# Second SAGE layer: the per-edge-slot means move from the Vector engine to the Scalar engine

A Trainium2 kernel in raw Bass, reviewed for correctness before it was run.

## The reference

~~~python
import numpy as np
import jax
import jax.numpy as jnp
def _softmax(x, axis=-1):
    return jax.nn.softmax(x, axis=axis)
def _gelu(x):
    return jax.nn.gelu(x, approximate=True)
def _silu(x):
    return jax.nn.silu(x)
def _sigmoid(x):
    return jax.nn.sigmoid(x)
def _layernorm(x, axis=-1, eps=1e-05):
    m = jnp.mean(x, axis=axis, keepdims=True)
    v = jnp.var(x, axis=axis, keepdims=True)
    return (x - m) / jnp.sqrt(v + eps)
def _scatter_add(tgt, idx, src, axis=0):
    return tgt.at[idx].add(src)
def _segment_sum(src, seg, n):
    return jax.ops.segment_sum(src, seg, n)
kernel_name = 'mk_gnn_resnorm_d4_gnn_r32_29faef'
def setup_inputs(seed: int=0):
    np.random.seed(seed)
    _w = jnp.asarray
    def _rec_inputs():
        import jax
        import jax.numpy as jnp
        _gk = jax.random.key(seed)
        x = -0.000202 + 1 * jax.random.normal(jax.random.fold_in(_gk, 1), (50000, 128), jnp.float32)
        src = jax.random.randint(jax.random.fold_in(_gk, 2), (25000,), 0, 50000, jnp.int32)
        dst = jnp.minimum((50000 * jax.random.uniform(jax.random.fold_in(_gk, 3), (25000,)) ** 2.0).astype(jnp.int32), 49999)
        _o = jnp.argsort(dst, stable=True)
        src = src[_o]
        dst = dst[_o]
        edge_attr_64 = -9.77346e-05 + 0.999888 * jax.random.normal(jax.random.fold_in(_gk, 12), (25000, 64), jnp.float32)
        return (x, src, dst, edge_attr_64)
    x, src, dst, edge_attr_64 = _rec_inputs()
    def _L0_gnn_setup():
        import jax, jax.numpy as jnp
        import numpy as np
        N_NODES = 50000
        N_EDGES = 25000
        H = 128
        B = 64
        NEG_SLOPE = 0.01
        key = jax.random.key(seed)
        k1, k2, k3, k4, k5 = jax.random.split(key, 5)
        feat = jax.random.normal(k1, (N_NODES, H), dtype=jnp.float32)
        gdf_feat = jax.random.normal(k2, (N_EDGES, B), dtype=jnp.float32)
        W = jax.random.normal(k3, (H, 2 * H + B), dtype=jnp.float32) * 0.05
        b = jnp.zeros((H,), dtype=jnp.float32)
        src = jax.random.randint(k4, (N_EDGES,), 0, N_NODES, dtype=jnp.int64)
        dst = jax.random.randint(k5, (N_EDGES,), 0, N_NODES, dtype=jnp.int64)
        return {'feat': feat, 'gdf_feat': gdf_feat, 'W': W, 'b': b, 'src': src, 'dst': dst}
    _L0_gnn_all = _L0_gnn_setup()
    _L0_gnn_in = {k: v for k, v in _L0_gnn_all.items() if k in ('W', 'b')}
    del _L0_gnn_all
    def _L1_gnn_setup():
        import jax, jax.numpy as jnp
        import numpy as np
        N_NODES = 50000
        N_EDGES = 50000
        F_IN = 128
        UNITS = 128
        LEAKY_SLOPE = 0.2
        key = jax.random.key(seed)
        k1, k2, k3, k4 = jax.random.split(key, 4)
        node_states = jax.random.normal(k1, (N_NODES, F_IN), dtype=jnp.float32)
        edges = jax.random.randint(k2, (N_EDGES, 2), 0, N_NODES, dtype=jnp.int32)
        kernel = jax.random.normal(k3, (F_IN, UNITS), dtype=jnp.float32) * (1.0 / np.sqrt(F_IN))
        kernel_attention = jax.random.normal(k4, (2 * UNITS, 1), dtype=jnp.float32) * (1.0 / np.sqrt(2 * UNITS))
        return {'node_states': node_states, 'edges': edges, 'kernel': kernel, 'kernel_attention': kernel_attention}
    _L1_gnn_all = _L1_gnn_setup()
    _L1_gnn_in = {k: v for k, v in _L1_gnn_all.items() if k in ('kernel', 'kernel_attention')}
    del _L1_gnn_all
    def _L2_gnn_setup():
        import jax, jax.numpy as jnp
        import numpy as np
        N_NODES = 50000
        N_EDGES = 25000
        IN_F = 128
        HID = 128
        OUT_F = 128
        def _mean_aggr(x, src, dst, n):
            s = jax.ops.segment_sum(x[src], dst, num_segments=n)
            cnt = jax.ops.segment_sum(jnp.ones((src.shape[0],), x.dtype), dst, num_segments=n)
            return s / jnp.maximum(cnt, 1.0)[:, None]
        def _sage(x, src, dst, Wl, b, Wr):
            m = _mean_aggr(x, src, dst, x.shape[0])
            return m @ Wl.T + b + x @ Wr.T
        key = jax.random.key(seed)
        ks = jax.random.split(key, 8)
        x = jax.random.normal(ks[0], (N_NODES, IN_F), dtype=jnp.float32)
        edge_index = jax.random.randint(ks[1], (2, N_EDGES), 0, N_NODES, dtype=jnp.int64)
        s1 = 1.0 / np.sqrt(IN_F)
        s2 = 1.0 / np.sqrt(HID)
        return {'x': x, 'edge_index': edge_index, 'layer': 0, 'W1l': jax.random.uniform(ks[2], (HID, IN_F), jnp.float32, -s1, s1), 'b1': jnp.zeros((HID,), jnp.float32), 'W1r': jax.random.uniform(ks[3], (HID, IN_F), jnp.float32, -s1, s1), 'W2l': jax.random.uniform(ks[4], (OUT_F, HID), jnp.float32, -s2, s2), 'b2': jnp.zeros((OUT_F,), jnp.float32), 'W2r': jax.random.uniform(ks[5], (OUT_F, HID), jnp.float32, -s2, s2)}
    _L2_gnn_all = _L2_gnn_setup()
    _L2_gnn_in = {k: v for k, v in _L2_gnn_all.items() if k in ('W1l', 'b1', 'W1r', 'W2l', 'b2', 'W2r')}
    del _L2_gnn_all
    def _L3_gnn_setup():
        import jax, jax.numpy as jnp
        import numpy as np
        import math
        N_NODES = 625
        N_EDGES = 20000
        IN_F = 128
        HID = 32
        HEADS = 4
        OUT_F = 128
        EPS = 1e-05
        def _gat_forward(x, edge_index, qw, kw, ln_gamma, ln_beta, out_w, out_b):
            n = x.shape[0]
            row, col = (edge_index[0], edge_index[1])
            scale = jnp.float32(math.sqrt(HID))
            Q = jnp.einsum('nf,hfd->hnd', x, qw)
            K = jnp.einsum('nf,hfd->hnd', x, kw)
            Qr = Q[:, row]
            alpha = jnp.einsum('hed,hed->he', Qr, K[:, col]) / scale
            seg_max = jax.vmap(lambda a: jax.ops.segment_max(a, col, num_segments=n))(alpha)
            a = jnp.exp(alpha - seg_max[:, col])
            denom = jax.vmap(lambda e: jax.ops.segment_sum(e, col, num_segments=n))(a)
            a = a / denom[:, col]
            msg = Qr * a[..., None]
            agg = jax.vmap(lambda m: jax.ops.segment_sum(m, col, num_segments=n))(msg)
            h = jnp.transpose(agg, (1, 0, 2)).reshape(n, HEADS * HID)
            mu = jnp.mean(h, axis=-1, keepdims=True)
            var = jnp.mean((h - mu) ** 2, axis=-1, keepdims=True)
            h = (h - mu) / jnp.sqrt(var + EPS) * ln_gamma + ln_beta
            h = h * jax.nn.sigmoid(h)
            return h @ out_w + out_b
        key = jax.random.key(seed)
        ks = jax.random.split(key, 8)
        s_in = 1.0 / math.sqrt(IN_F)
        s_cat = 1.0 / math.sqrt(HID * HEADS)
        x = jax.random.normal(ks[0], (N_NODES, IN_F), dtype=jnp.float32)
        edge_index = jax.random.randint(ks[1], (2, N_EDGES), 0, N_NODES, dtype=jnp.int32)
        qw = jax.random.uniform(ks[2], (HEADS, IN_F, HID), jnp.float32, -s_in, s_in)
        kw = jax.random.uniform(ks[3], (HEADS, IN_F, HID), jnp.float32, -s_in, s_in)
        ln_gamma = jnp.ones((HID * HEADS,), jnp.float32)
        ln_beta = jnp.zeros((HID * HEADS,), jnp.float32)
        out_w = jax.random.uniform(ks[4], (HID * HEADS, OUT_F), jnp.float32, -s_cat, s_cat)
        out_b = jax.random.uniform(ks[5], (OUT_F,), jnp.float32, -s_cat, s_cat)
        return {'x': x, 'edge_index': edge_index, 'qw': qw, 'kw': kw, 'ln_gamma': ln_gamma, 'ln_beta': ln_beta, 'out_w': out_w, 'out_b': out_b}
    _L3_gnn_all = _L3_gnn_setup()
    _L3_gnn_in = {k: v for k, v in _L3_gnn_all.items() if k in ('qw', 'kw', 'ln_gamma', 'ln_beta', 'out_w', 'out_b')}
    del _L3_gnn_all
    return {'x': x, 'src': src, 'dst': dst, 'edge_attr_64': edge_attr_64, 'L0_gnn_W': _L0_gnn_in['W'], 'L0_gnn_b': _L0_gnn_in['b'], 'L1_gnn_kernel': _L1_gnn_in['kernel'], 'L1_gnn_kernel_attention': _L1_gnn_in['kernel_attention'], 'L2_gnn_W1l': _L2_gnn_in['W1l'], 'L2_gnn_b1': _L2_gnn_in['b1'], 'L2_gnn_W1r': _L2_gnn_in['W1r'], 'L2_gnn_W2l': _L2_gnn_in['W2l'], 'L2_gnn_b2': _L2_gnn_in['b2'], 'L2_gnn_W2r': _L2_gnn_in['W2r'], 'L3_gnn_qw': _L3_gnn_in['qw'], 'L3_gnn_kw': _L3_gnn_in['kw'], 'L3_gnn_ln_gamma': _L3_gnn_in['ln_gamma'], 'L3_gnn_ln_beta': _L3_gnn_in['ln_beta'], 'L3_gnn_out_w': _L3_gnn_in['out_w'], 'L3_gnn_out_b': _L3_gnn_in['out_b']}
def reference(x, src, dst, edge_attr_64, L0_gnn_W, L0_gnn_b, L1_gnn_kernel, L1_gnn_kernel_attention, L2_gnn_W1l, L2_gnn_b1, L2_gnn_W1r, L2_gnn_W2l, L2_gnn_b2, L2_gnn_W2r, L3_gnn_qw, L3_gnn_kw, L3_gnn_ln_gamma, L3_gnn_ln_beta, L3_gnn_out_w, L3_gnn_out_b):
    import jax
    import jax.numpy as jnp
    def _L0_gnn_ref(feat, gdf_feat, W, b, src, dst):
        import jax, jax.numpy as jnp
        import numpy as np
        N_NODES = 50000
        N_EDGES = 25000
        H = 128
        B = 64
        NEG_SLOPE = 0.01
        n_nodes = feat.shape[0]
        z = jnp.concatenate([feat[src], feat[dst], gdf_feat], axis=-1)
        z = z @ W.T + b
        msg = jax.nn.sigmoid(z) * jnp.where(z > 0, z, NEG_SLOPE * z)
        return jax.ops.segment_sum(msg, dst, num_segments=n_nodes)
    def _L1_gnn_ref(node_states, edges, kernel, kernel_attention):
        import jax, jax.numpy as jnp
        import numpy as np
        N_NODES = 50000
        N_EDGES = 50000
        F_IN = 128
        UNITS = 128
        LEAKY_SLOPE = 0.2
        n_nodes = node_states.shape[0]
        units = kernel.shape[1]
        dst = edges[:, 0]
        src = edges[:, 1]
        h = jnp.matmul(node_states, kernel)
        a_dst = kernel_attention[:units, 0]
        a_src = kernel_attention[units:, 0]
        score_dst = jnp.matmul(h, a_dst)
        score_src = jnp.matmul(h, a_src)
        scores = jax.nn.leaky_relu(score_dst[dst] + score_src[src], negative_slope=LEAKY_SLOPE)
        scores = jnp.exp(jnp.clip(scores, -2.0, 2.0))
        scores_sum = jax.ops.segment_sum(scores, dst, num_segments=n_nodes)
        attention_norm = scores / scores_sum[dst]
        out = jax.ops.segment_sum(h[src] * attention_norm[:, None], dst, num_segments=n_nodes)
        return out
    def _L2_gnn_ref(x, edge_index, layer, W1l, b1, W1r, W2l, b2, W2r):
        import jax, jax.numpy as jnp
        import numpy as np
        N_NODES = 50000
        N_EDGES = 25000
        IN_F = 128
        HID = 128
        OUT_F = 128
        def _mean_aggr(x, src, dst, n):
            s = jax.ops.segment_sum(x[src], dst, num_segments=n)
            cnt = jax.ops.segment_sum(jnp.ones((src.shape[0],), x.dtype), dst, num_segments=n)
            return s / jnp.maximum(cnt, 1.0)[:, None]
        def _sage(x, src, dst, Wl, b, Wr):
            m = _mean_aggr(x, src, dst, x.shape[0])
            return m @ Wl.T + b + x @ Wr.T
        src, dst = (edge_index[0], edge_index[1])
        h = jax.nn.relu(_sage(x, src, dst, W1l, b1, W1r))
        out = _sage(h, src, dst, W2l, b2, W2r)
        return out
    def _L3_gnn_ref(x, edge_index, qw, kw, ln_gamma, ln_beta, out_w, out_b):
        import jax, jax.numpy as jnp
        import numpy as np
        import math
        N_NODES = 625
        N_EDGES = 20000
        IN_F = 128
        HID = 32
        HEADS = 4
        OUT_F = 128
        EPS = 1e-05
        def _gat_forward(x, edge_index, qw, kw, ln_gamma, ln_beta, out_w, out_b):
            n = x.shape[0]
            row, col = (edge_index[0], edge_index[1])
            scale = jnp.float32(math.sqrt(HID))
            Q = jnp.einsum('nf,hfd->hnd', x, qw)
            K = jnp.einsum('nf,hfd->hnd', x, kw)
            Qr = Q[:, row]
            alpha = jnp.einsum('hed,hed->he', Qr, K[:, col]) / scale
            seg_max = jax.vmap(lambda a: jax.ops.segment_max(a, col, num_segments=n))(alpha)
            a = jnp.exp(alpha - seg_max[:, col])
            denom = jax.vmap(lambda e: jax.ops.segment_sum(e, col, num_segments=n))(a)
            a = a / denom[:, col]
            msg = Qr * a[..., None]
            agg = jax.vmap(lambda m: jax.ops.segment_sum(m, col, num_segments=n))(msg)
            h = jnp.transpose(agg, (1, 0, 2)).reshape(n, HEADS * HID)
            mu = jnp.mean(h, axis=-1, keepdims=True)
            var = jnp.mean((h - mu) ** 2, axis=-1, keepdims=True)
            h = (h - mu) / jnp.sqrt(var + EPS) * ln_gamma + ln_beta
            h = h * jax.nn.sigmoid(h)
            return h @ out_w + out_b
        return _gat_forward(x, edge_index, qw, kw, ln_gamma, ln_beta, out_w, out_b)
    edge_index = jnp.stack([src, dst])
    edge_index_t = jnp.stack([src, dst], axis=1)
    x = _layernorm(x + _L0_gnn_ref(x, edge_attr_64, L0_gnn_W, L0_gnn_b, src, dst), axis=-1)
    x = _layernorm(x + _L1_gnn_ref(x, edge_index_t, L1_gnn_kernel, L1_gnn_kernel_attention), axis=-1)
    x = _layernorm(x + _L2_gnn_ref(x, edge_index, 0, L2_gnn_W1l, L2_gnn_b1, L2_gnn_W1r, L2_gnn_W2l, L2_gnn_b2, L2_gnn_W2r), axis=-1)
    x = _layernorm(x + _L3_gnn_ref(x, edge_index, L3_gnn_qw, L3_gnn_kw, L3_gnn_ln_gamma, L3_gnn_ln_beta, L3_gnn_out_w, L3_gnn_out_b), axis=-1)
    return x
_drawn_inputs = setup_inputs
def setup_inputs(seed=0):
    import zlib
    import numpy as np
    out = dict(_drawn_inputs(seed))
    spreads = {'L0_gnn_b': (0.0, 0.1),
     'L2_gnn_b1': (0.0, 0.1),
     'L2_gnn_b2': (0.0, 0.1),
     'L3_gnn_ln_gamma': (1.0, 0.2),
     'L3_gnn_ln_beta': (0.0, 0.288)}
    factors = {'L3_gnn_kw': 3.931}
    for name, (base, spread) in spreads.items():
        noise = np.random.default_rng([zlib.crc32(name.encode()), seed]).standard_normal(out[name].shape)
        drawn = base * np.exp(spread * noise) if base else spread * noise
        out[name] = jnp.asarray(drawn.astype(out[name].dtype))
    for name, factor in factors.items():
        out[name] = (out[name] * factor).astype(out[name].dtype)
    return out
~~~

## The kernel before

This version passed the check below.

Parts that the change does not touch are left out, as marked.

~~~python
import concourse.bass as bass
from concourse import mybir
from contextlib import ExitStack
P = 128
F = 128
FE = 64
N_NODES = 50000
N_EDGES = 25000
T = 196
FULL_P = N_EDGES // T
LAST_T = N_EDGES - FULL_P * T
SLOTS = P * T
J = 4
STEPS = T // J
DJ = 8
DENSE_FULL = N_NODES // (P * DJ)
TAIL_P = (N_NODES - DENSE_FULL * P * DJ) // DJ
DENSE_STEPS = DENSE_FULL + 1
WJ = 7
WIDE_STEPS = T // WJ
TAIL_PARTS = ((0, TAIL_P // 16 * 16), (TAIL_P // 16 * 16, TAIL_P))
HEADS, HID = 4, 32
EPS = 1e-5
FAR = 1 << 20
PAD_NODE = 65535
PAD_SOURCE = N_NODES + P - 1
LOW = 1e30
STEEP = 32.0
TIE = 11.0 / 128
TIE_PART = 0.0040701
HALF_UP = 1.5 * (1 << 23)
# ... lines 32 to 46 left out
class Signal:
    def __init__(self, sem, base, per):
        self.sem, self.base, self.per = sem, base, per
    def at(self, steps):
# ... lines 51 to 67 left out
def wait_done(eng, signal, g):
    eng.wait_ge(signal.sem, signal.per * g.index() + (signal.base + signal.per))
def wait_part(eng, signal, g, part):
    eng.wait_ge(signal.sem, signal.per * g.index() + (signal.base + part))
def wait_free(eng, signal, g):
    if not g.first_use():
        eng.wait_ge(signal.sem, signal.per * g.index() + (signal.base - signal.per))
    elif signal.base:
        eng.wait_ge(signal.sem, signal.base)
def wait_free4(eng, signal, g):
# ... lines 78 to 80 left out
    else:
        eng.wait_ge(signal.sem, 4 * signal.per * g.of4 + (signal.base + signal.per * (g.q - 3)))
def wait_previous(eng, signal, g):
    if not (isinstance(g.k, int) and g.index() == 0 and signal.base == 0):
        eng.wait_ge(signal.sem, signal.per * g.index() + signal.base)
def wait_landed(eng, ring, g):
    if ring.dense and is_tail(g):
# ... lines 88 to 96 left out
def settle(eng):
    eng.nop(nofuse=True)
def pipeline(eng, looped, stages, per=2):
    longest = max(lag for lag, _, _ in stages)
    def at(s):
# ... lines 102 to 117 left out
def unrolled(eng, *stages):
    for s in range(max(lag for lag, _ in stages) + STEPS):
        for lag, stage in stages:
            if 0 <= s - lag < STEPS:
                stage(step(s - lag))
def edges(*stages):
    return [(lag, stage, STEPS) for lag, stage in stages]
def wide_edges(*stages):
# ... lines 126 to 130 left out
def gnn_program(nc, x, src, dst, edge_attr, w0, b0, w_gat, att, w1l, b1, w1r, w2l, b2, w2r,
# ... lines 132 to 135 left out
    ALU = mybir.AluOpType
    ACT = mybir.ActivationFunctionType
    AX = mybir.AxisListType.X
    ctx = ExitStack()
    with ctx:
        def sb(name, shape, dt=fp32):
            return ctx.enter_context(nc.sbuf_tensor(name, shape, dt))
        def sem(name):
            return ctx.enter_context(nc.semaphore(name))
# ... lines 145 to 148 left out
        def table(name, rows):
            return nc.dram_tensor(name, (rows, F), fp32, kind="Internal").ap()
# ... lines 151 to 154 left out
        ACC_W = F + HEADS
        gat_sums = nc.dram_tensor("gat_sums", (DENSE_STEPS * P * DJ + J * P, ACC_W), fp32, kind="Internal").ap()
        acc_dump = nc.dram_tensor("acc_dump", (SLOTS, ACC_W), fp32, kind="Internal").ap()
        ea_last = nc.dram_tensor("ea_last", (T, FE), fp32, kind="Internal").ap()
        src_line = nc.dram_tensor("src_line", (T * P,), fp32, kind="Internal").ap()
# ... lines 160 to 206 left out
        FIX_VAR = 2 * T + DENSE_STEPS * DJ
# ... lines 208 to 269 left out
        NORM = {k: (sb(f"{k}_stats", [P, 2, n, 3]), sb(f"{k}_root", [P, 2, n]),
# ... lines 271 to 283 left out
        ps = [[ctx.enter_context(nc.psum_tensor(f"ps{i}{b}", [P, J * F], fp32)) for b in range(2)] for i in range(4)]
# ... lines 285 to 296 left out
        PER = {"accd": J, "ended": J, "spread": J, "dpe": 2, "dact": 2}
        def norm(k, inverted=True):
            return [f"{k}_{n}" for n in ("bn", "ve", "rt", "nm")] + [f"{k}_rc"] * inverted
        LAYERS = {
# ... lines 301 to 348 left out
        LAYER_NO = {n: i for i, n in enumerate(("msg", "sage1", "sage2", "att2"))}
        EARLY_EXP = 4 * WJ
        FIX_OWN_AT, FIX_IN_AT = (16, 32, 64, 80), (16, 16, 32, 48)
        FIX, LAST_B = Step(STEPS // 2, STEPS % 2), (STEPS - 1) % 2
        WIDE_FIX, WIDE_LAST_B = Step(WIDE_STEPS // 2, WIDE_STEPS % 2), (WIDE_STEPS - 1) % 2
# ... lines 354 to 372 left out
        def _(sp):
# ... lines 374 to 413 left out
            def dump_and_store(L, tab):
                def dump(g):
                    wait_done(sp, L["accd"], g)
                    sp.dma_start(acc_rows(g), acc[:, g.b, :, :]).then_inc(L["dumped"].sems[g.b], 16)
                def store(g):
                    wait_done(sp, L["newd"], g)
# ... lines 420 to 433 left out
            D = flow["nodes1"]
# ... lines 435 to 440 left out
            L = flow["msg"]
# ... lines 442 to 462 left out
            L = flow["gat"]
            wait_all(sp, flow["msg"]["stored"])
            sp.wait_ge(fix_out_sem, 16 * 1)
            def load_own_back(L, tab, to):
# ... lines 467 to 476 left out
            L, D = flow["x2"], flow["nodes2"]
# ... lines 478 to 495 left out
            L, D = flow["sage1"], flow["nodes3"]
# ... lines 497 to 503 left out
            L = flow["sage2"]
# ... lines 505 to 513 left out
            L, D = flow["att1"], flow["nodes4"]
            wait_all(sp, flow["nodes3"]["n_out"])
            wait_all(sp, flow["sage2"]["stored"])
            sp.wait_ge(fix_out_sem, 16 * 3)
            def store_q(g):
# ... lines 519 to 522 left out
            L = flow["att2"]
            wait_all(sp, flow["att1"]["stored"])
            def load_q(g):
                wait_free(sp, L["msgd"], g)
                sp.dma_start(node_in[:, g.b, 0:WJ, :], wide_rows(q_rows, F, g)).then_inc(L["qin"].sems[g.b], 16)
            def dump_wide(g):
# ... lines 529 to 537 left out
        def _(pool):
# ... lines 539 to 583 left out
            def fix_gather(L, idx, *owns):
# ... lines 585 to 594 left out
                return n
            def fix_scatter(L, tab, idx, rows, n, out_ring="stored", made=new_rows[:, FIX.b, 0, :], steps=STEPS):
                wait_all(pool, L[out_ring])
                pool.wait_ge(L["newd"].sem, L["newd"].at(steps + 1))
# ... lines 599 to 603 left out
            L = flow["msg"]
# ... lines 605 to 614 left out
            G = flow["gat"]
            wait_all(pool, flow["nodes1"]["n_zero"])
            pool.wait_ge(dummies_zero, 16)
            def add_sums(g):
                wait_done(pool, G["cp_b"], g)
                wait_done(pool, G["rep2"], g)
                if not (isinstance(g.k, int) and g.index() == 0):
                    pool.wait_ge(G["added"].sem, G["added"].per * g.index())
                settle(pool)
                for j in range(J):
# ... lines 625 to 628 left out
            L = flow["x2"]
# ... lines 630 to 638 left out
            L = flow["sage1"]
# ... lines 640 to 645 left out
            L = flow["sage2"]
# ... lines 647 to 650 left out
            L = flow["att1"]
# ... lines 652 to 655 left out
            L = flow["att2"]
# ... lines 657 to 671 left out
        def _(pe):
# ... lines 673 to 701 left out
            def open_rows(L, times, used):
                pe.wait_ge(L["newd"].sem, L["newd"].at(STEPS + 1))
                if used:
                    pe.wait_ge(used.sem, used.at(STEPS + 1))
                te.matmul(ps[1][0][:, 0:F], back_carry[:, :], new_rows[:, FIX.b, 0, :], start=True, stop=True).then_inc(opened, 1)
                pe.wait_ge(opened, times)
            def carry(L, width, used, steps=STEPS, last=acc[:, LAST_B, J - 1, :]):
                pe.wait_ge(L["accd"].sem, L["accd"].at(steps))
                pe.wait_ge(used.sem, used.at(steps))
                te.matmul(ps[0][0][:, 0:width], sum_carry[:, :], last[:, 0:width],
                          start=True, stop=True).then_inc(carried, 1)
            L = flow["msg"]
# ... lines 714 to 751 left out
            L = flow["gat"]
# ... lines 753 to 790 left out
            D = flow["nodes2"]
# ... lines 792 to 826 left out
            L = flow["sage1"]
            def sage_transpose(g, jn=J):
                wait_done(pe, L["msgd"], g)
                transpose_step(L, g, 0, msg, "tr_a", "cp_a", jn)
                if g is FIX:
                    pe.wait_ge(fix_own_in, FIX_OWN_AT[LAYER_NO["sage1" if L is flow["sage1"] else "sage2"]])
                    transpose_tiles(L, g, 1, fix_own[:, 0:1, :], "tr_b", "cp_b", jn)
                else:
# ... lines 835 to 855 left out
            L = flow["sage2"]
# ... lines 857 to 872 left out
            L = flow["att1"]
# ... lines 874 to 896 left out
            L = flow["att2"]
            pe.wait_ge(max_at, 3)
            def att_back_transpose(g, jn=WJ):
                wait_done(pe, L["msg0"], g)
                wait_free(pe, L["cp_a"], g)
                for j in range(jn):
                    last = te.transpose(ps[g.b][j // J][:, j % J * F:(j % J + 1) * F], node_out[:, g.b, j, :], ident[:, :])
                last.then_inc(L["tr_a"].sem, 1)
            def att_project(g, jn=WJ):
                wait_done(pe, L["cp_a"], g)
# ... lines 907 to 921 left out
        def _(act):
            sc = nc.scalar
            act.wait_ge(cols_in, 16 * 5)
            sc.activation(sbeta_col, beta_col, ACT.Silu).then_inc(act_prep, 1)
            def roots(L, k):
                def root(g, jn=None):
                    pn, jn = dense_p(g) if k == "n" else P, jn or (J if k == "e" else DJ)
                    wait_done(act, L[f"{k}_ve"], g)
                    at = NORM[k][1][0:pn, g.b, 0:jn]
                    sc.activation(at, at, ACT.Sqrt).then_inc(L[f"{k}_rt"].sem, 1)
                return root
            def normed_rows(L, k, rows, to, made, out_ring=None, used=(), root_of=None):
# ... lines 934 to 946 left out
            def copy_out(L, g, bank, to, produced, copied, free, jn=J):
                wait_done(act, L[produced], g)
                wait_free(act, L[free], g)
                sc.activation(to[:, g.b, 0:jn * F], ps[bank][g.b][:, 0:jn * F], ACT.Copy).then_inc(L[copied].sem, 1)
            L = flow["msg"]
            def copy_ends(g):
                copy_out(L, g, 0, t_a, "tr_a", "cp_a", "mm")
                copy_out(L, g, 1, t_b, "tr_b", "cp_b", "mm")
                wait_done(act, L["tr_e"], g)
                sc.activation(t_e[0:FE, g.b, :], ps[2][0][0:FE, :], ACT.Copy).then_inc(L["cp_e"].sem, 1)
            def silu_messages(g):
                wait_done(act, L["mm"], g)
                wait_free(act, L["msgd"], g)
                sc.activation(gate[:, g.b, :, :].rearrange("p j f -> p (j f)"), ps[3][g.b][:, :], ACT.Silu)\
                    .then_inc(L["sig"].sem, 1)
            def count_past(h):
                def make(g):
# ... lines 964 to 966 left out
                    for i in range(2):
                        j, at = 2 * h + i, i * (T + 1)
                        sc.activation(gaps[:, g.b, j, 0:T], ps[2][1][:, at:at + T], ACT.Tanh, bias=one_of(srcb, g, j), scale=-STEEP,
                                      accum_out=hit4[:, g.b, j:j + 1])
                    sc.activation(hit4[:, g.b, J + 2 * h:J + 2 * h + 2], ps[2][1][:, T:2 * T + 2:T + 1], ACT.Copy).then_inc(L["dact"].sem, 1)
                return make
            def x1_rows(g, jn=J):
# ... lines 974 to 982 left out
            act.wait_ge(var_made, 1)
            sc.activation(spreads[:, :], spreads[:, :], ACT.Sqrt).then_inc(std_made, 1)
            L = flow["gat"]
            def exp_scores(g):
                wait_done(act, L["e2"], g)
                wait_free(act, L["wgt"], g)
                wait_free(act, L["w_lo"], g)
                sc.activation(edge4[:, g.b, 4, :], edge4[:, g.b, 3, :], ACT.Exp).then_inc(L["expd"].sem, 1)
            def gat_copy_sums(g):
                wait_done(act, L["mm"], g)
                wait_free(act, L["mm2"], g)
                sc.activation(t_c[:, g.b, :], ps[2][g.b][:, :], ACT.Copy).then_inc(L["cp_a"].sem, 1)
            def gat_copy_projected(g):
                wait_free4(act, L["added"], g)
# ... lines 997 to 1000 left out
            def same_to_bf16(g):
# ... lines 1002 to 1006 left out
                last.then_inc(L["same_bf"].sem, 1)
            pipeline(act, STEPS, edges((1, exp_scores), (3, gat_copy_projected), (2, same_to_bf16), (2, gat_copy_sums)), per=4)
            L, D = flow["x2"], flow["nodes2"]
            banks = [(h, slice(h * J * F, (h + 1) * J * F)) for h in range(2)]
            def nodes_copy_x2t(g):
                wait_done(act, D["x2tp"], g)
                wait_free(act, D["h1p"], g)
                for h, c in banks:
                    last = sc.activation(node_x2t[:, g.b, c], ps[0][h][:, :], ACT.Copy)
                last.then_inc(D["x2tc"].sem, 1)
            def nodes_relu(g):
                wait_done(act, D["h1p"], g)
                wait_free(act, D["h1tp"], g)
                for h, c in banks:
                    last = sc.activation(node_h1t[:, g.b, c], ps[1][h][:, :], ACT.Relu, bias=b1_col)
                last.then_inc(D["h1tc"].sem, 1)
            def nodes_copy_h1(g):
                pn = dense_p(g)
                wait_done(act, D["h1tp"], g)
                wait_drained(act, D["n_h1"], g)
                for h, _ in banks:
                    last = sc.activation(node_h1[0:pn, g.b, h * J:(h + 1) * J, :].rearrange("p j f -> p (j f)"),
                                         ps[2][h][0:pn, :], ACT.Copy)
                last.then_inc(D["h1c"].sem, 1)
            pipeline(act, DENSE_FULL, [
                nodes(3, nodes_copy_x2t), nodes(4, nodes_copy_h1), nodes(3, nodes_relu),
                nodes(2, normed_rows(D, "n", node_in, node_out, "n_row", "n_out", ("x2tp", "y")))]
                + edges((2, normed_rows(L, "e", pre, new_rows, "newd", "stored")))
                + [nodes(1, roots(D, "n"))] + edges((1, roots(L, "e"))))
            L = flow["sage1"]
            def sage_copies(g, jn=J):
                copy_out(L, g, 0, t_a, "tr_a", "cp_a", "mm", jn)
                copy_out(L, g, 1, t_b, "tr_b", "cp_b", "mm", jn)
            def sage_relu(g, jn=J):
                wait_done(act, L["mm"], g)
                wait_free(act, L["mm2"], g)
                sc.activation(t_c[:, g.b, 0:jn * F], ps[2][g.b][:, 0:jn * F], ACT.Relu, bias=b1_col).then_inc(L["cp_c"].sem, 1)
            def h1_rows(g, jn=J):
                wait_done(act, L["mm2"], g)
                wait_drained(act, L["stored"], g)
                sc.activation(new_rows[:, g.b, 0:jn, :].rearrange("p j f -> p (j f)"), ps[3][g.b][:, 0:jn * F], ACT.Copy)\
                    .then_inc(L["newd"].sem, 1)
            D = flow["nodes3"]
            pipeline(act, DENSE_FULL, [nodes(1, roots(D, "n"))] + edges((2, h1_rows))
                     + [nodes(1, normed_rows(D, "n", node_in, node_out, "n_row", "n_out"))]
                     + edges((1, sage_relu), (0, sage_copies)))
            sage_copies(FIX, 1)
            sage_relu(FIX, 1)
            h1_rows(FIX, 1)
            L = flow["sage2"]
            new_x3, root = normed_rows(L, "e", pre, new_rows, "newd", "stored"), roots(L, "e")
            pipeline(act, STEPS, edges((3, new_x3), (2, root), (0, sage_copies)))
            sage_copies(FIX, 1)
            root(FIX, 1)
            new_x3(FIX, 1)
            L, D = flow["att1"], flow["nodes4"]
            def att_copies(g):
                copy_out(L, g, 0, t_a, "tr_a", "cp_a", "mm")
                copy_out(L, g, 1, t_b, "tr_b", "cp_b", "mm2")
            def queries_keys_out(g):
                wait_done(act, L["mm"], g)
                wait_drained(act, L["stored"], g)
                wait_free(act, L["pre"], g)
                if g.first_use():
                    act.wait_ge(opened, 4)
                sc.activation(new_rows[:, g.b, :, :].rearrange("p j f -> p (j f)"), ps[2][g.b][:, :], ACT.Copy)\
                    .then_inc(L["newd"].sem, 1)
                wait_done(act, L["mm2"], g)
                sc.activation(gate[:, g.b, :, :].rearrange("p j f -> p (j f)"), ps[3][g.b][:, :], ACT.Copy,
                              scale=float(HID) ** -0.5).then_inc(L["cp_c"].sem, 1)
            pipeline(act, DENSE_FULL, [nodes(1, roots(D, "n")), nodes(1, normed_rows(D, "n", node_in, node_out, "n_row", "n_out"))]
                     + edges((1, queries_keys_out), (0, att_copies)))
            for i, (lo, hi) in enumerate(((0, EARLY_EXP), (EARLY_EXP, T))):
                act.wait_ge(max_at, 3 + i)
                sc.activation(alpha[:, lo:hi, :].rearrange("p t h -> p (t h)"), tmp_a[:, lo:hi, :].rearrange("p t h -> p (t h)"),
                              ACT.Exp).then_inc(exp_made, 1)
            L = flow["att2"]
            wait_all(act, flow["nodes4"]["n_out"])
            def silu(g, jn=WJ):
                wait_done(act, L["tr_a"], g)
                wait_free(act, L["mm"], g)
                for lo in range(0, jn, J):
                    n = min(J, jn - lo) * F
                    last = sc.activation(wide_t[g.b][:, lo * F:lo * F + n], ps[g.b][lo // J][:, 0:n], ACT.Silu,
                                         bias=beta_col, scale=gamma_col)
                last.then_inc(L["cp_a"].sem, 1)
            normed_tiles = normed_rows(L, "n", node_h1, node_out, "msg0", None, ("tr_a",))
            new_x4_tiles = normed_rows(L, "a", node_y, wide_new, "newd", "scattered")
            def normed(g, jn=WJ):
                normed_tiles(g, jn)
            def new_x4(g, jn=WJ):
                new_x4_tiles(g, jn)
            att_root, x4_root = roots(L, "n"), roots(L, "a")
            pipeline(act, WIDE_STEPS, wide_edges((3, x4_root), (1, att_root), (3, new_x4), (1, normed), (1, silu)))
            att_root(WIDE_FIX, 1)
            normed(WIDE_FIX, 1)
# ... lines 1103 to 1106 left out
        def _(dve):
# ... lines 1108 to 1178 left out
            def stats(L, k, g, rows, pn, n):
# ... lines 1180 to 1183 left out
                last.then_inc(L[f"{k}_bn"].sem, 1)
            def variances(L, k, g, pn, n, root):
                wait_done(dve, L[f"{k}_bn"], g)
                v.tensor_scalar(root[0:pn, 0:n], NORM[k][0][0:pn, g.b, 0:n, 2], 1.0 / F, EPS, ALU.mult, ALU.add).then_inc(L[f"{k}_ve"].sem, 1)
            def moments(*works):
                for L, k, g, rows, pn, n in works:
                    stats(L, k, g, rows, pn, n)
                for L, k, g, rows, pn, n in works:
                    variances(L, k, g, pn, n, NORM[k][1][:, g.b, :])
            def shift_of(L, k, g, pn, n, root):
                v.scalar_tensor_tensor(NORM[k][2][0:pn, g.b, 0:n], NORM[k][0][0:pn, g.b, 0:n, 1], -1.0, root, ALU.mult, ALU.mult)\
                    .then_inc(L[f"{k}_nm"].sem, 1)
            def canon_only(L, g, at, n):
                v.tensor_tensor(at, at, fours(canon, g) if g is not FIX else ones[:, 0:n], ALU.mult).then_inc(L["e_cn"].sem, 1)
                wait_done(dve, L["e_cn"], g)
            def shifts(L, k, only_canon=False):
                def make(g, jn=None):
                    pn, jn = dense_p(g) if k == "n" else P, jn or (J if k == "e" else DJ)
                    at = NORM[k][1][0:pn, g.b, 0:jn]
                    wait_done(dve, L[f"{k}_rt"], g)
                    v.reciprocal(at, at).then_inc(L[f"{k}_rc"].sem, 1)
                    wait_done(dve, L[f"{k}_rc"], g)
                    if only_canon:
# ... lines 1207 to 1225 left out
            def running_sums(L, g, rows, width, rows4=None):
                for j in range(J):
                    running_sum(L, j, rows, width, rows4)(g)
            def fix_sums(L, width, times, to=acc[:, FIX.b, 0, :], tiles=J):
                n = LAYER_NO[next(k for k in flow if flow[k] is L)]
                dve.wait_ge(fix_in, FIX_IN_AT[n])
# ... lines 1232 to 1235 left out
            L = flow["msg"]
            def message_sums(g):
                wait_done(dve, L["sig"], g)
                v.scalar_tensor_tensor(msg[:, g.b, :, 0:F], gate[:, g.b, :, :], 0.01, gate[:, g.b, :, :], ALU.mult, ALU.max)\
                    .then_inc(L["msgd"].sem, 1)
                wait_done(dve, L["msgd"], g)
                running_sums(L, g, msg, F)
            def dots(rows, vec, to, scratch, jn=J):
# ... lines 1244 to 1255 left out
            def x1_sums(g, jn=J):
                wait_free(dve, L["newd"], g)
                wait_done(dve, L["accd"], g)
                v.tensor_tensor(pre[:, g.b, 0:jn, :], fix_own[:, 0:1, :] if g is FIX else own4[g.q], acc[:, g.b, 0:jn, 0:F], ALU.add).then_inc(L["pre"].sem, 1)
                wait_done(dve, L["pre"], g)
                pairs("e", g, pre[:, g.b, :, :], jn).then_inc(L["e_bn"].sem, 1)
                dots(pre[:, g.b, :, :], vdst_bc, fix_dot[:, :] if g is FIX else dots4[:, g.b, 0, :], msg_scratch[0], jn).then_inc(L["pdot"].sem, 1)
                wait_done(dve, L["e_bn"], g)
                spread_of(spreads[:, FIX_VAR:] if g is FIX else fours(spreads, g), NORM["e"][0][:, g.b, 0:jn, 2]).then_inc(L["e_ve"].sem, 1)
            def keep_slot_dots(g):
                wait_done(dve, L["pdot"], g)
# ... lines 1267 to 1282 left out
            D = flow["nodes1"]
# ... lines 1284 to 1371 left out
            dve.wait_ge(std_made, 1)
            v.reciprocal(fix_root[:, :], spreads[:, FIX_VAR:]).then_inc(std_made, 1)
            link(v.reciprocal(at_slots, at_slots))
            v.tensor_tensor(slot_score[:, :], slot_dot[:, :], at_slots, ALU.mult).then_inc(slots_scored, 1)
# ... lines 1376 to 1410 left out
            L = flow["gat"]
# ... lines 1412 to 1431 left out
            def dst_dots(g):
                wait_part(dve, L["spread"], g, J)
                dots(row4[g.q], vsrc_bc, edge4[:, g.b, 1, :], bc[:, 0, :, :]).then_inc(L["score"].sem, 1)
            def pick_scores(g):
                wait_done(dve, L["look"], g)
# ... lines 1437 to 1441 left out
            def scale_dots(g):
                wait_done(dve, L["score"], g)
                v.tensor_tensor(edge4[:, g.b, 1, :], edge4[:, g.b, 1, :], fours(dst_root, back(g)), ALU.mult).then_inc(L["scaled"].sem, 1)
            def add_others(g):
                wait_done(dve, L["scaled"], g)
                v.tensor_tensor(edge4[:, g.b, 2, :], edge4[:, g.b, 1, :], fours(other_score, back(g)), ALU.add).then_inc(L["others"].sem, 1)
            def add_scores(g):
                wait_done(dve, L["sel"], g)
                wait_done(dve, L["others"], g)
                v.tensor_tensor(edge4[:, g.b, 2, :], edge4[:, g.b, 0, :], edge4[:, g.b, 2, :], ALU.add).then_inc(L["e0"].sem, 1)
            def leaky_scores(g):
                wait_done(dve, L["e0"], g)
                v.scalar_tensor_tensor(edge4[:, g.b, 5, :], edge4[:, g.b, 2, :], 0.2, edge4[:, g.b, 2, :], ALU.mult, ALU.max)\
                    .then_inc(L["e1"].sem, 1)
            def clip_scores(g):
                wait_free(dve, L["expd"], g)
                wait_done(dve, L["e1"], g)
                v.tensor_scalar(edge4[:, g.b, 3, :], edge4[:, g.b, 5, :], -2.0, 2.0, ALU.max, ALU.min).then_inc(L["e2"].sem, 1)
            def row_weights(g):
                wait_done(dve, L["expd"], g)
                v.tensor_tensor(key4[:, g.b, 0, :], edge4[:, g.b, 4, :], fours(dst_root, back(g)), ALU.mult).then_inc(L["wgt"].sem, 1)
            def same_sources(g):
                wait_done(dve, L["wgt"], g)
# ... lines 1465 to 1511 left out
            L, D = flow["x2"], flow["nodes2"]
            def add_means(*works):
# ... lines 1514 to 1520 left out
                for M, (rcs, rc0, rc1, made), g, rows, row_sums, recips, inverse, to, pn, jn in works:
                    wait_done(dve, M[rc0], g)
                    v.reciprocal(recips[0:pn, g.b, 1, 0:jn], recips[0:pn, g.b, 1, 0:jn]).then_inc(M[rc1].sem, 1)
                for M, (rcs, rc0, rc1, made), g, rows, row_sums, recips, inverse, to, pn, jn in works:
                    wait_done(dve, M[rc1], g)
# ... lines 1526 to 1538 left out
            def make_x2(g):
# ... lines 1540 to 1543 left out
                    pn, at = dense_p(g), bass.ds(g.index() * DJ + 2 * T, DJ)
                    sums_works.append((D, ("n_rcs", "n_rc0", "n_rc1", "n_pre"), g, node_in, node_sums, node_recip, spreads[0:pn, at], node_in, pn, DJ))
                    norm_works.append((D, "n", g, node_in, eps_of[0:pn, at], pn, DJ))
                wait_landed(dve, L["own"], g)
                wait_landed(dve, L["gathered"], g)
                wait_free(dve, L["newd"], g)
                sums_works.append((L, ("rcs", "rc0", "rc1", "pre"), g, own_rows, sums, edge4, fours(spreads, g), pre, P, J))
                norm_works.append((L, "e", g, pre, fours(eps_of, g), P, J))
                add_means(*sums_works)
                moments_over(*norm_works)
            def nodes_y(g):
                pn = dense_p(g)
                wait_done(dve, D["yp"], g)
                wait_drained(dve, D["n_y"], g)
                for h in range(2):
                    rows = slice(h * J, (h + 1) * J)
                    last = v.tensor_tensor(node_y[0:pn, g.b, rows, :].rearrange("p j f -> p (j f)"), ps[3][h][0:pn, :],
                                           node_out[0:pn, g.b, rows, :].rearrange("p j f -> p (j f)"), ALU.add)
                last.then_inc(D["y"].sem, 1)
            pipeline(dve, DENSE_FULL, [nodes(2, shifts(D, "n"))] + edges((2, shifts(L, "e"))) + [nodes(4, nodes_y)]
                     + edges((1, make_x2)))
            def plain_sums(g):
                wait_quad(dve, L["quad"], g)
                running_sums(L, g, None, F + 1, src4)
            def means(g, jn=J):
                wait_done(dve, L["accd"], g)
                v.reciprocal(edge4[:, g.b, 5, 0:jn], acc[:, g.b, 0:jn, F]).then_inc(L["rcp"].sem, 1)
                wait_free(dve, L["tr_a"], g)
                wait_done(dve, L["rcp"], g)
                for j in range(jn):
                    last = v.tensor_scalar(msg[:, g.b, j, 0:F], acc[:, g.b, j, 0:F], edge4[:, g.b, 5, j:j + 1], None, ALU.mult)
                last.then_inc(L["msgd"].sem, 1)
            def sums_and_means(g):
                plain_sums(g)
                means(g)
            v.memset(src_rows[:, :, :, F:F + 1], 1.0)
            v.memset(sums[:, :, :, F:F + 1], 1.0).then_inc(ones_set, 1)
            dve.wait_ge(ones_set, 1)
            L = flow["sage1"]
            v.memset(fix_acc[:, 0:F], 0.0).then_inc(ones_set, 1)
            v.tensor_scalar(fix_acc[:, F:F + 1], fix_skip[:, :], 1.0 / FAR, None, ALU.mult).then_inc(ones_set, 1)
            dve.wait_ge(ones_set, 3)
            def inverse_counts(g):
                wait_done(dve, L["accd"], g)
                v.reciprocal(edge4[:, g.b, 5, :], acc[:, g.b, :, F]).then_inc(L["rcp"].sem, 1)
            def mean_and_first(j):
                def make(g):
                    if j == 0:
                        wait_free(dve, L["tr_a"], g)
                        wait_done(dve, L["rcp"], g)
                    made = v.tensor_scalar(msg[:, g.b, j, 0:F], acc[:, g.b, j, 0:F], edge4[:, g.b, 5, j:j + 1], None, ALU.mult)
                    if j == J - 1:
                        made.then_inc(L["msgd"].sem, 1)
                    wait_part(dve, L["ended"], g, j)
                    v.scalar_tensor_tensor(fix_acc[:, 0:F + 1], acc[:, g.b, j, 0:F + 1], one_of(first_done, g, j), fix_acc[:, 0:F + 1],
                                           ALU.mult, ALU.add).then_inc(L["ended"].sem, 1)
                return make
            D = flow["nodes3"]
            firsts = [(0, mean_and_first(j)) for j in range(J)]
            pipeline(dve, DENSE_FULL, edges((0, plain_sums)) + [nodes(1, shifts(D, "n"))] + edges((0, inverse_counts), *firsts)
                     + [nodes(0, node_moments(D))], per=4)
            dve.wait_ge(L["ended"].sem, L["ended"].at(STEPS))
            fix_sums(L, F + 1, 2)
            means(FIX, 1)
            L = flow["sage2"]
            def x3_sums(g, jn=J):
                if g is not FIX:
                    wait_landed(dve, L["own2"], g)
                own = fix_own[:, 1, :] if g is FIX else own2_rows[:, g.b, :, :].rearrange("p j f -> p (j f)")
                wait_done(dve, L["mm"], g)
                wait_free(dve, L["newd"], g)
                v.tensor_tensor(pre[:, g.b, 0:jn, :].rearrange("p j f -> p (j f)"), ps[3][g.b][:, 0:jn * F],
                                own, ALU.add).then_inc(L["pre"].sem, 1)
            def x3_moments(g, jn=J):
                wait_done(dve, L["pre"], g)
                moments((L, "e", g, pre, P, jn))
            x3_shifts = shifts(L, "e", True)
            def sources_landed(g):
                wait_quad(dve, L["quad"], g)
            run = [(0, running_sum(L, j, None, F + 1, src4)) for j in range(J)]
            pipeline(dve, STEPS, edges((3, x3_shifts), (0, sources_landed), run[0], (2, x3_sums), run[1], (2, x3_moments), run[2], run[3],
                                       (0, means)), per=4)
            fix_sums(L, F + 1, 3)
            means(FIX, 1)
            x3_sums(FIX, 1)
            x3_moments(FIX, 1)
            x3_shifts(FIX, 1)
            L, D = flow["att1"], flow["nodes4"]
            spread = [(0, spread_row(L, i, own_rows, msg, "tr_b")) for i in range(J)]
            take_open_rows(3)
            dve.wait_ge(opened, 4)
            def products(g):
                wait_done(dve, L["newd"], g)
                wait_done(dve, L["cp_c"], g)
                wait_free(dve, L["score"], g)
                v.tensor_tensor(pre[:, g.b, :, :], new_rows[:, g.b, :, :], gate[:, g.b, :, :], ALU.mult).then_inc(L["pre"].sem, 1)
            def score_sums(g):
                wait_done(dve, L["pre"], g)
                v.tensor_reduce(alpha[:, bass.ds(back(g).index() * J, J), :], pre[:, g.b, :, :].rearrange("p j (h e) -> p j h e", e=HID),
                                axis=AX, op=ALU.add).then_inc(L["score"].sem, 1)
            def nodes_x3_more(g):
                pn = dense_p(g)
                wait_landed(dve, D["n_in"], g)
                v.tensor_tensor(node_in[0:pn, g.b, :, :], node_in[0:pn, g.b, :, :],
                                local3_bc[0:pn, None, :].to_broadcast([pn, DJ, F]), ALU.add).then_inc(D["n_pre"].sem, 1)
            def nodes_x3_moments(g):
                pn = dense_p(g)
                wait_done(dve, D["n_pre"], g)
                wait_free(dve, D["n_row"], g)
                moments((D, "n", g, node_in, pn, DJ))
            def node_inverses(g):
                at = NORM["n"][1][0:dense_p(g), g.b, :]
                wait_done(dve, D["n_rt"], g)
                v.reciprocal(at, at).then_inc(D["n_rc"].sem, 1)
            def node_shifts(g):
                pn = dense_p(g)
                wait_done(dve, D["n_rc"], g)
                shift_of(D, "n", g, pn, DJ, NORM["n"][1][0:pn, g.b, :])
            pipeline(dve, DENSE_FULL, edges(spread[0]) + [nodes(1, node_inverses)] + edges(spread[1]) + [nodes(1, node_shifts)]
                     + edges(spread[2], (2, products), spread[3], (2, score_sums)) + [nodes(0, nodes_x3_more), nodes(0, nodes_x3_moments)])
            dve.wait_ge(L["score"].sem, L["score"].at(STEPS))
            for h in range(HEADS):
                last = v.tensor_tensor_scan(run_max[:, :, h], pen_ahead[:, :], alpha[:, :, h], -LOW, ALU.add, ALU.max)
            link(last)
            for h in range(HEADS):
                last = v.tensor_tensor_scan(seg_max[:, ::-1, h], pen_back[:, ::-1], run_max[:, ::-1, h], -LOW, ALU.add, ALU.max)
# ... lines 1670 to 1689 left out
            L = flow["att2"]
            def attended_rows(g):
# ... lines 1692 to 1696 left out
                v.tensor_tensor(node_sums[:, g.b, 0:WJ, 0:F].rearrange("p j (h e) -> p j h e", e=HID),
                                node_in[:, g.b, 0:WJ, :].rearrange("p j (h e) -> p j h e", e=HID),
                                a[:, :, :, None].to_broadcast([P, WJ, HEADS, HID]), ALU.mult)
                v.tensor_copy(node_sums[:, g.b, 0:WJ, F:ACC_W], a).then_inc(L["msgd"].sem, 1)
            def wide_sum(j):
                def add(g):
                    if j == 0:
                        wait_drained(dve, L["dumped"], g)
                        wait_done(dve, L["msgd"], g)
                    wait_part(dve, L["accd"], g, j)
                    before = wide_acc[g.b][:, j - 1, :] if j else wide_acc[1 - g.b][:, WJ - 1, :]
# ... lines 1708 to 1710 left out
            def attended(g, jn=WJ):
                wait_done(dve, L["accd"], g)
                at = wide_recip[:, g.b, 0:jn, :]
                v.tensor_scalar_max(at, wide_acc[g.b][:, 0:jn, F:ACC_W], 1e-30).then_inc(L["rcp"].sem, 1)
                wait_done(dve, L["rcp"], g)
                v.reciprocal(at, at).then_inc(L["rcp2"].sem, 1)
                wait_done(dve, L["rcp2"], g)
                wait_free(dve, L["msg0"], g)
# ... lines 1719 to 1758 left out
            def inverses(k):
                def make(g):
                    at = NORM[k][1][:, g.b, 0:DJ]
                    wait_done(dve, L[f"{k}_rt"], g)
                    v.reciprocal(at, at).then_inc(L[f"{k}_rc"].sem, 1)
                return make
            def shift_only(k):
# ... lines 1766 to 1784 left out
_INS = ["x", "src", "dst", "edge_attr_64", "L0_gnn_W", "L0_gnn_b", "L1_gnn_kernel", "L1_gnn_kernel_attention",
        "L2_gnn_W1l", "L2_gnn_b1", "L2_gnn_W1r", "L2_gnn_W2l", "L2_gnn_b2", "L2_gnn_W2r", "L3_gnn_qw", "L3_gnn_kw",
        "L3_gnn_ln_gamma", "L3_gnn_ln_beta", "L3_gnn_out_w", "L3_gnn_out_b"]
def kernel(**inputs):
# ... lines 1789 to 1794 left out
    for name in _INS:
        a = _np.ascontiguousarray(inputs[name])
        arrays[f"in_{name}_dram"] = a
        args.append(nc.dram_tensor(f"in_{name}_dram", a.shape, _mybir.dt.from_np(a.dtype), kind="ExternalInput").ap())
    out = nc.dram_tensor("out_0_dram", (N_NODES, F), _mybir.dt.float32, kind="ExternalOutput").ap()
# ... lines 1800 to 1803 left out
~~~

## The change

The change takes the four multiplications per step that turn running sums into means in `sage2` off the Vector engine, which already carries the running sums, the residual add and the layer-norm statistics. The Vector engine keeps only one reciprocal of the four counts per step, through `inverse_counts`. The Scalar engine multiplies the rows with `ACT.Copy` and a per-partition scale in the new `mean_rows`, then raises `msgd` for the transposes. `sage_copies` moves to lag 1 so that the Scalar engine does not wait for transposes of the means it has just made, and the reciprocal waits for `msgd` before reusing its `edge4` row.

~~~diff
--- before.py
+++ after.py
@@ -1054,9 +1054,16 @@
             sage_relu(FIX, 1)
             h1_rows(FIX, 1)
             L = flow["sage2"]
             new_x3, root = normed_rows(L, "e", pre, new_rows, "newd", "stored"), roots(L, "e")
-            pipeline(act, STEPS, edges((3, new_x3), (2, root), (0, sage_copies)))
+            def mean_rows(g, jn=J):
+                wait_free(act, L["tr_a"], g)
+                wait_done(act, L["rcp"], g)
+                for j in range(jn):
+                    last = sc.activation(msg[:, g.b, j, 0:F], acc[:, g.b, j, 0:F], ACT.Copy, scale=edge4[:, g.b, 5, j:j + 1])
+                last.then_inc(L["msgd"].sem, 1)
+            pipeline(act, STEPS, edges((3, new_x3), (2, root), (1, sage_copies), (0, mean_rows)))
+            mean_rows(FIX, 1)
             sage_copies(FIX, 1)
             root(FIX, 1)
             new_x3(FIX, 1)
             L, D = flow["att1"], flow["nodes4"]
@@ -1582,11 +1589,13 @@
             L = flow["sage1"]
             v.memset(fix_acc[:, 0:F], 0.0).then_inc(ones_set, 1)
             v.tensor_scalar(fix_acc[:, F:F + 1], fix_skip[:, :], 1.0 / FAR, None, ALU.mult).then_inc(ones_set, 1)
             dve.wait_ge(ones_set, 3)
-            def inverse_counts(g):
+            def inverse_counts(g, jn=J):
                 wait_done(dve, L["accd"], g)
-                v.reciprocal(edge4[:, g.b, 5, :], acc[:, g.b, :, F]).then_inc(L["rcp"].sem, 1)
+                if L is flow["sage2"]:
+                    wait_free(dve, L["msgd"], g)
+                v.reciprocal(edge4[:, g.b, 5, 0:jn], acc[:, g.b, 0:jn, F]).then_inc(L["rcp"].sem, 1)
             def mean_and_first(j):
                 def make(g):
                     if j == 0:
                         wait_free(dve, L["tr_a"], g)
@@ -1621,11 +1630,11 @@
             def sources_landed(g):
                 wait_quad(dve, L["quad"], g)
             run = [(0, running_sum(L, j, None, F + 1, src4)) for j in range(J)]
             pipeline(dve, STEPS, edges((3, x3_shifts), (0, sources_landed), run[0], (2, x3_sums), run[1], (2, x3_moments), run[2], run[3],
-                                       (0, means)), per=4)
+                                       (0, inverse_counts)), per=4)
             fix_sums(L, F + 1, 3)
-            means(FIX, 1)
+            inverse_counts(FIX, 1)
             x3_sums(FIX, 1)
             x3_moments(FIX, 1)
             x3_shifts(FIX, 1)
             L, D = flow["att1"], flow["nodes4"]
~~~

## The check

The check is the build for the chip, then a run in the instruction-level simulator with its race detector on. The run must end, and the outputs must be finite and agree with the reference within bounds. The ways it can end:

A. it passes
B. a data race: two accesses to the same memory (SBUF, PSUM or DRAM) that nothing orders, a PSUM bank conflict among them
C. a semaphore race: a wait that different increments can meet, or an increment or clear that is not ordered with a wait and can change what the wait sees
D. deadlock or hang: instructions wait on each other for ever, whether the build finds the cycle, the simulator stops, or the run times out
E. NaN or inf turns up in an output or on the way
F. wrong values: finite, but they differ from the reference by more than the check allows
G. a read of memory that was never written or still holds another tile's data, or an access out of bounds
H. the build refuses the kernel: no space, an operand or instruction that the hardware rules do not allow, or a check of the builder such as low-precision accumulation
I. the chip stops the program with an error

## The review, before the run

The central change is that `acc` and `edge4[:, :, 5, :]` now cross between the Vector and Scalar engines in `sage2`, and `msg` from Scalar to PE. Before, Vector wrote and read `acc` itself for the means. The Trainium skill's architecture overview says engines run in parallel and are ordered only by semaphores, so each crossing needs a path.

**`msg`.** Scalar writes it and PE reads it after `wait_done(pe, L["msgd"], g)`. Reuse is held by `wait_free(act, L["tr_a"], g)`. At first use that waits for the base, which should cover the transposes of `sage1`. Safe.

**`edge4` row 5.** Vector writes it and Scalar reads it after `wait_done(act, L["rcp"], g)`. The rewrite two steps later is behind the new `wait_free(dve, L["msgd"], g)`. Safe.

**`acc`, write then read.** `inverse_counts` waits for `accd` of step g before it raises `rcp`, and Scalar waits for `rcp`. Safe.

**`acc`, read then overwrite.** `mean_rows(g)` reads `acc[:, g.b, j, 0:F]`; `run[0]` of step g+2 overwrites slot j = 0 of the same half.
- The new `msgd` wait does not cover this. `inverse_counts(g+1)` waits only for `msgd` of g-1, and `inverse_counts(g+2)` comes after all four running sums of g+2.
- In steady state another path covers it. Vector step g+2 starts with `x3_shifts(g-1)`, which waits for `e_rt` of g-1. Scalar raises that in `root(g-1)` of its step g+1, after `mean_rows(g)` of its step g. The skill's TensorE page calls the Scalar queue strict FIFO, so the overwrite is ordered.
- At the start the path is missing. With g = 0 the overwrite is in Vector step 2, and `x3_shifts` has lag 3, so it has not begun.
- Waits visible before `run[0](2)`: `inverse_counts(0)` and `inverse_counts(1)` are first uses and wait only for the base of `msgd`; `sources_landed(2)` waits for gathered rows. `x3_sums(0)`, which waits for `mm` of step 0 and so implies `mean_rows(0)`, stands after `run[0]` in the list.
- So j = 1, 2, 3 of step 2 are ordered and j = 0 is not. `acc[:, 0, 0, :]` can be overwritten by Vector while Scalar's first Copy of step 0 reads it.
- Step 3 is covered: `x3_shifts(0)` waits for `root(0)` in Scalar step 2, after `mean_rows(1)`.

The body of `running_sum` is not shown. It probably waits for the dump of the same half, but the dump waits for `accd` of step 0, not for Scalar. Only a late dump queued behind a load that itself waits for a transpose would close the gap. This is the place that deserves the least trust.

**The end.** With STEPS = 49, FIX has index 49 and half 1. `fix_sums` writes `acc[:, 1, 0, :]` after `x3_shifts(48)` has waited for the last `root`, which follows every `mean_rows` of the pipeline. `mean_rows(FIX, 1)` waits for `rcp` of index 49, which `inverse_counts(FIX, 1)` raises. Safe.

**Counts.** `rcp` and `msgd` each rise once per step plus once for FIX, 50 in all, as before. `msgd` now has a different incrementing engine, but Scalar's first increment follows `rcp(0)`, which follows Vector's wait for the base.

**Deadlock.** Scalar step s does `new_x3(s-3)`, `root(s-2)`, `sage_copies(s-1)`, `mean_rows(s)`. `root(s-2)` needs Vector's `x3_sums(s-2)`, hence `mm(s-2)`, hence `sage_copies(s-2)` in Scalar step s-1. Vector's `inverse_counts(s)` needs `mean_rows(s-2)`. No cycle found.

**Closures.** `inverse_counts` reads `L` when called, so the `L is flow["sage2"]` test holds in the second layer only. The `sage1` fix step still uses `means`.

**Numerics and build.** The product of sum and reciprocal stays fp32. A per-partition scale operand is already used in `silu`. Shapes are `[P, F]` and `[P, 1]`.

A: 27%, B: 62%, C: 2%, D: 4%, E: 0.5%, F: 2%, G: 0.5%, H: 2%, I: 0%

Forecast: B

## The result

The version failed with a data race.

~~~text
RaceCondition: Single-core race (core 0)
WRITE(acc) without proper synchronization with prior op READ(acc) which is Activation instruction #2703, but this WRITE is only synchronized with Activation instructions through #2702.
Prior Instruction I-10165 : ACT Activation wait:S[rcp]>=51 out=[dt.float32@msg_set:[[1056, 128], [1, 128]]] in=[dt.float32@acc_set:[[1056, 128], [1, 128]], 0, dt.float32@edge4_set+20:[[48, 128], [1, 1]], 0] func=ActivationFunctionType.Copy 
Current Instruction I-14925 : DVE TensorScalarPtr wait:S[accd]>=408 out=[dt.float32@acc_set:[[1056, 128], [1, 129]]] in=[dt.float32@acc_set+924:[[1056, 128], [1, 129]], dt.float32@keep_set+8:[[196, 128], [1, 1]], dt.float32@sums_set:[[1056, 128], [1, 129]]] op0=AluOpType.mult reverse0=False op1=AluOpType.add reverse1=False apply_transpose=False is_tensor_scalar_addr=False is_scalar_tensor_tensor=True is_tensor_tensor_scan=False negate_second_output=False  update:S[accd]++1
~~~

## The repair

A later version passed the same check. Against the failing version:

~~~diff
--- before.py
+++ after.py
@@ -1586,20 +1586,18 @@
             v.memset(src_rows[:, :, :, F:F + 1], 1.0)
             v.memset(sums[:, :, :, F:F + 1], 1.0).then_inc(ones_set, 1)
             dve.wait_ge(ones_set, 1)
             L = flow["sage1"]
             v.memset(fix_acc[:, 0:F], 0.0).then_inc(ones_set, 1)
             v.tensor_scalar(fix_acc[:, F:F + 1], fix_skip[:, :], 1.0 / FAR, None, ALU.mult).then_inc(ones_set, 1)
             dve.wait_ge(ones_set, 3)
             def inverse_counts(g, jn=J):
                 wait_done(dve, L["accd"], g)
-                if L is flow["sage2"]:
-                    wait_free(dve, L["msgd"], g)
                 v.reciprocal(edge4[:, g.b, 5, 0:jn], acc[:, g.b, 0:jn, F]).then_inc(L["rcp"].sem, 1)
             def mean_and_first(j):
                 def make(g):
                     if j == 0:
                         wait_free(dve, L["tr_a"], g)
                         wait_done(dve, L["rcp"], g)
                     made = v.tensor_scalar(msg[:, g.b, j, 0:F], acc[:, g.b, j, 0:F], edge4[:, g.b, 5, j:j + 1], None, ALU.mult)
                     if j == J - 1:
                         made.then_inc(L["msgd"].sem, 1)
@@ -1623,18 +1621,19 @@
                 wait_free(dve, L["newd"], g)
                 v.tensor_tensor(pre[:, g.b, 0:jn, :].rearrange("p j f -> p (j f)"), ps[3][g.b][:, 0:jn * F],
                                 own, ALU.add).then_inc(L["pre"].sem, 1)
             def x3_moments(g, jn=J):
                 wait_done(dve, L["pre"], g)
                 moments((L, "e", g, pre, P, jn))
             x3_shifts = shifts(L, "e", True)
             def sources_landed(g):
                 wait_quad(dve, L["quad"], g)
+                wait_free(dve, L["msgd"], g)
             run = [(0, running_sum(L, j, None, F + 1, src4)) for j in range(J)]
             pipeline(dve, STEPS, edges((3, x3_shifts), (0, sources_landed), run[0], (2, x3_sums), run[1], (2, x3_moments), run[2], run[3],
                                        (0, inverse_counts)), per=4)
             fix_sums(L, F + 1, 3)
             inverse_counts(FIX, 1)
             x3_sums(FIX, 1)
             x3_moments(FIX, 1)
             x3_shifts(FIX, 1)
             L, D = flow["att1"], flow["nodes4"]
~~~

## Which parts matter

Each of these was run through the same check:

- only the part of the repair at lines 1595 to 1596 (from `if L is flow["sage2"]:`) of the failing version: failed with a data race, as before
- only the part of the repair at lines 1632 to 1632 (from `run = [(0, running_sum(L, j, None, F + 1, src4)) for j in range(J)]`) of the failing version: passed the check

## Why

The fault is that `mean_rows` moved a read of `acc` to the Scalar engine, while the wait added on the Vector engine stands behind the writes that needed it.

**The two instructions, counted out.**
- The prior op is an ACT Copy reading `acc` at offset 0 and scaled by `edge4_set+20`. With 48 values per partition in `edge4`, offset 20 is half 0, row 5, slot 0.
- It waits for `rcp` >= 51. `sage1` raises `rcp` 49 times in its pipeline and once for FIX, so the base is 50 and 51 belongs to step 0. This is the first Copy of `mean_rows(0)`, slot j = 0.
- The current op is a Vector running sum writing `acc` at offset 0, again half 0, slot 0. It reads the previous sum at `acc_set+924` = 7 * 132, which is half 1, slot 3.
- Its keep column is `keep_set+8`, and 8 = 2 * J + 0, so it is `run[0]` of step 2.
- Its wait, `accd` >= 408, fits `base + per * 2 + 0` with base 400. `accd` counts Vector's own running sums, so it says nothing about Scalar.

**Why nothing orders them.** Vector step 2 follows the list `(3, x3_shifts), (0, sources_landed), run[0], (2, x3_sums), ...`.
- `x3_shifts` has lag 3 and does not run yet.
- `sources_landed` waited only for gathered rows.
- `inverse_counts(0)` and `inverse_counts(1)` are first uses, so their new `wait_free(dve, L["msgd"], g)` waits only for the base of `msgd`.
- `x3_sums(0)` waits for `mm` of step 0, which follows `mean_rows(0)`, but it stands after `run[0]`.
- `inverse_counts(2)` would wait for `msgd` of step 0, but it comes after all four running sums of step 2.

The message agrees: the write is ordered with Activation instructions through #2702, and the read is #2703. In the version before, `means` read `acc` on Vector, ahead of the running sums of step 1 that this write's wait on `accd` counts, so that wait covered the read.

**The repair.** The line that removes the fault is `wait_free(dve, L["msgd"], g)` inside `sources_landed`. At step 2 it waits for base + 2 - 1, which is `msgd` of step 0. That increment sits on the last of the four Copies, and the Scalar queue is in order, so all four reads have finished before `run[0]` may write. This is a cure: it orders the real read before the real write. It comes before `inverse_counts` in the same step, so it also protects the reuse of `edge4` row 5 in the pipeline; the fix step, which does not call `sources_landed`, comes after `x3_shifts(48)`.

Deleting the `if L is flow["sage2"]:` wait has nothing to do with the race. That part alone failed as before, and the part in `sources_landed` alone passed with the old wait still present. The full repair shows that the old wait is not needed once the new one stands.

**Not settled.** The tool reports one race. That steps 3 and later are already ordered through `x3_shifts` and `root` follows from the code, but no run tested it separately. The body of `running_sum` is not printed; the message shows only that its waits did not reach this read.

## On a chip

The hazard is real on a chip: if Scalar fell far enough behind, slot 0 of step 0 could get, in whole or in part, a running sum of step 2 times the reciprocal of a step 0 count. This rests on the code and on the Trainium skill's architecture overview, which says that engines run in parallel and that unsynchronised access to the same memory is a real hazard. Nothing shown tells whether real timing would let it happen, since Vector has all of step 1 to do between the two.

## The review in hindsight

The review forecast B and named the exact pair: slot 0 of half 0, read by Scalar in step 0 and overwritten by `run[0]` of step 2. The deciding step was to ask where the new wait stands in Vector's order, not merely whether it exists: "`inverse_counts(g+2)` comes after all four running sums of g+2".

It then counted the start apart from the steady state, noticing that `x3_shifts` with lag 3 had not begun in step 2 and that `x3_sums(0)`, which would have implied `mean_rows(0)`, stands after `run[0]`. That told it that j = 0 was the unordered slot, as the message shows.

It left open whether the unprinted body of `running_sum` holds a wait that closes the gap, and said so. The run showed that no such wait reaches the read. Its count of 50 `rcp` increments per layer agrees with the `rcp` >= 51 in the message. No real flaw stands out.

## What to carry to other kernels

When a read moves to another engine, list every buffer it reads, and for each find the wait that the next writer passes before its first write, not merely somewhere in the same step. Here a correct wait placed after the running sums protected `edge4` but not `acc`; the same wait placed before them protected both. In a pipeline with lags, check the first trips by themselves, because an order carried by a late stage does not exist until that stage has begun.
